# A change to a kernel

A Trainium2 kernel in raw Bass. Each change is traced through the code before it is run; then its result is given, and at the end why.

## The inputs

The reference program's inputs, by name, type and shape:

~~~text
x: float32 [3125, 16]
src: int32 [103125]
dst: int32 [103125]
edge_attr_16: float32 [103125, 16]
edge_type_90: int32 [103125]
edge_weight: float32 [103125]
L0_gnn_W1: float32 [16, 32]
L0_gnn_b1: float32 [32]
L0_gnn_W2: float32 [32, 16]
L0_gnn_b2: float32 [16]
L1_gnn_Ws: float32 [16, 16]
L1_gnn_Wa: float32 [1, 48]
L1_gnn_weight: float32 [30, 16, 16]
L1_gnn_w_comp: float32 [90, 30]
L2_gnn_weight: float32 [16]
L2_gnn_self_loop_weight: float32 []
L3_gnn_W_msg: float32 [16, 256]
L3_gnn_b_msg: float32 [256]
L3_gnn_W_attn: float32 [16, 256]
L3_gnn_b_attn: float32 [256]
~~~

## The kernel

This version passes the check below. Parts that the changes do not touch are left out, as marked.

~~~python
import concourse.bass as bass
from concourse import mybir
from contextlib import ExitStack
FP32 = mybir.dt.float32
BF16 = mybir.dt.bfloat16
I32 = mybir.dt.int32
U32 = mybir.dt.uint32
ALU = mybir.AluOpType
ACT = mybir.ActivationFunctionType
X = mybir.AxisListType.X
ds = bass.ds
DVE, PE, ACTE, SP = mybir.EngineType.DVE, mybir.EngineType.PE, mybir.EngineType.Activation, mybir.EngineType.SP
N, E, F, H1, R, B = 3125, 103125, 16, 32, 90, 30
P = 125
T = N // P
C = E // P
G = 3
GROUPS = C // G
GE = G * P
PARTS = 5
SLOTS = PARTS * G
TURNS = C // SLOTS
TE_PARTS = 2
STEPS = GROUPS + T
BLOCKS = STEPS // PARTS
SROWS = 100
SCOLS = STEPS // SROWS
FF = F * F
YW = F + 1
TB = 4
TBW = TB * P
NB = T // TB
EXTRA = STEPS - GROUPS
SPLIT_A, SPLIT_B = 5, E // 5
PIECE = 1875
PIECES = SPLIT_B // PIECE
KW = 6 * F + 3
NEG = -3.0e38
EPS = 1e-5
TINY = 1e-30
ROUND = 12582912.0
class Chain:
    def __init__(self, engine, sem):
        self.engine, self.sem, self.n = engine, sem, 0
    def __call__(self, ins):
        self.n += 1
        ins.then_inc(self.sem, 1)
        self.engine.wait_ge(self.sem, self.n)
class Trips(Chain):
    def __call__(self, ins):
        self.n += 16
        ins.then_inc(self.sem, 16)
        self.engine.wait_ge(self.sem, self.n)
class Signal:
    def __init__(self, sem, credit=0, base=0):
        self.sem, self.credit, self.base = sem, credit, base
    def give(self, engine):
        engine.sem_inc(self.sem, self.credit)
    def wait(self, engine, n):
        engine.wait_ge(self.sem, n + (self.credit + self.base))
    def on(self, ins):
        ins.then_inc(self.sem, 1)
class LoopChain:
    def __init__(self, engine, sem, turn, per_turn, base=0):
        self.engine, self.sem, self.value = engine, sem, turn * per_turn + base
    def __call__(self, ins):
        ins.then_inc(self.sem, 1)
        self.value = self.value + 1
        self.engine.wait_ge(self.sem, self.value)
class Carve:
    def __init__(self, arena):
        self.arena, self.at = arena, 0
# ... lines 73 to 86 left out
def build(nc, x, src_pc, dst_pc, dst_next_pc, src_flat, dst_flat, dst_prev_flat, group_ends, ef_pc, efT, type_pc,
          weight_pc, W1, b1, W2, b2, Ws, WaT, VT, wcompT, l2w, slw, Wmsg, bmsg, Wattn, battn, out):
    ctx = ExitStack()
    with ctx:
        def sb(name, shape, dt=FP32):
            return ctx.enter_context(nc.sbuf_tensor(name, shape, dt))
        def sem(name):
            return ctx.enter_context(nc.semaphore(name))
        def dram(name, shape, dt=FP32):
            return nc.dram_tensor(name, shape, dt, kind="Internal").ap()
# ... lines 97 to 102 left out
        ef_parts = dram("ef_parts", (KW, E), BF16)
        ident = sb("ident", [128, 128])
        iota = sb("iota", [128, 128])
        pcol = sb("pcol", [128, 1])
        step_base = sb("step_base", [P, STEPS])
        step_node = sb("step_node", [P, STEPS])
        step_dst = sb("step_dst", [P, STEPS * G, 2])
        src_i = sb("src_i", [P, C + SLOTS], I32)
        rel_idx = sb("rel_idx", [P, C + SLOTS], I32)
# ... lines 112 to 116 left out
        tab = sb("tab", [P, T, F])
        yn = sb("yn", [P, T, F])
# ... lines 119 to 121 left out
        cn = sb("cn", [P, T])
        b2_sb, l2w_sb, slw_sb = sb("b2_sb", [P, F]), sb("l2w_sb", [P, F]), sb("slw_sb", [P, 1])
        a2_row = sb("a2_row", [P, F])
        carry = sb("carry", [128, 2, GROUPS + 1])
        sched = sb("sched", [1, 2 * STEPS], I32)
        W6 = sb("W6", [KW, 2 * FF], BF16)
        ring = sb("ring", [P, SLOTS, YW])
# ... lines 129 to 131 left out
        both = wide[0:P, 0:2 * C * F].rearrange("p (h c f) -> p c h f", h=2, f=F)
        rows_of = edge_x[0:P, :].rearrange("p (c f) -> p c f", f=F)
        cut = Carve(edge_x)
# ... lines 135 to 146 left out
        ones = cut(1, P)
# ... lines 148 to 152 left out
        Macc = big[0:P, 0:(T + 1) * FF].rearrange("p (t w) -> p t w", w=FF)
        sums = big[0:P, :].rearrange("p (t i w) -> p t i w", i=F, w=2 * F)
        cut = Carve(big)
# ... lines 156 to 161 left out
        cut = Carve(msplit)
# ... lines 163 to 166 left out
        cut = Carve(msplit)
        SR = F * SPLIT_A
# ... lines 169 to 171 left out
        cut = Carve(work)
# ... lines 173 to 175 left out
        cut = Carve(work)
        S = cut(P, SLOTS, P)
# ... lines 178 to 183 left out
        ones16 = cut(P, C, dt=BF16)
        cut = Carve(work)
        efs = [cut(KW, GE, dt=BF16) for _ in range(2)]
        rows = [cut(128, GE) for _ in range(2)]
        at_b = cut.at
        e2 = cut(P, G, FF)
        run_max = cut(128, 2, GE)
        run_maxT = cut(P, G, FF)
        SE = [cut(P, G, P) for _ in range(2)]
        cut = Carve(work)
        cut.at = at_b
        ST = cut(P, GE, dt=BF16)
        SB = [cut(P, G, P) for _ in range(2)]
        em = [cut(P, G, F, 2 * F) for _ in range(2)]
        EP = [cut(P, G, F, 2 * F) for _ in range(2)]
        bank = ctx.enter_context(nc.psum_tensor("bank", [128, 8, 512], FP32))
        names = {}
        def ev(name):
            if name not in names:
                names[name] = sem(name)
            return names[name]
        PASSES = ["l0a", "l0b", "l1", "l2"]
        for n in ("inputs_dst", "inputs", "dve_chain", "pool_chain", "act_chain", "consts",
# ... lines 207 to 210 left out
                  "tab", "wrote",
                  "y_last_wrote", "f_in", "f_split", "f_out", "f_chain", "c_sum",
                  "var", "root",
                  "A_ef0", "A_ef1", "A_pen0", "A_pen1", "A_dve", "A_carry", "A_se", "A_tr", "A_trb",
                  "B_ef0", "B_ef1", "B_row0", "B_row1", "B_dve", "B_ex", "B_sc"):
            ev(n)
        s_slot = [sem(f"gathered_slot{k}") for k in range(SLOTS)]
        s_part = [sem(f"part_emptied{i}") for i in range(PARTS)]
# ... lines 219 to 224 left out
        TE_NO = {"l0a": 0, "l0b": 1, "l2": 2}
# ... lines 226 to 229 left out
        l3_rows = sem("l3_rows")
        A_w, A_scan = Signal(sem("A_w"), 2), Signal(sem("A_scan"), 2)
        A_e2, A_copy, A_sc, A_add = (Signal(sem(n), 1) for n in ("A_e2", "A_copy", "A_sc", "A_add"))
        B_w, B_st, B_p = Signal(sem("B_w"), 2), Signal(sem("B_st"), 2), Signal(sem("B_p"), 2)
        B_mg, B_em, B_d, B_add = (Signal(sem(n), 1) for n in ("B_mg", "B_em", "B_d", "B_add"))
        for n in ("settled", "parts_ready", "setup_free", "M_ready"):
            ev(n)
        N_FIRST, N_LOADS, N_TRIPS = 8, 18, 4
        block = ctx.enter_context(nc.Block())
        PASS_NO = {"l0a": 0, "l0b": 1, "l1": 2, "l2": 3, "l3": 4}
        TE_SLOTS = TE_PARTS * G
        def fetched_parts(p):
            return range(0 if p in ("l1", "l3") else TE_PARTS, PARTS)
        def settle(engine):
            engine.sem_inc(ev("settled"), 1)
        def scheduled(engine, first, n, greatest):
            return nc.values_load_multi_w_load_instructions(
                sched[0:1, ds(first, n)], engines=(engine,), min_val=0, max_val=greatest,
                skip_runtime_bounds_check_because="the schedule is clamped when it is computed")[1]
        def groups_of(engine, step, n):
            return scheduled(engine, step, n, GROUPS - 1)
        def tiles_of(engine, step, n):
            return scheduled(engine, step + STEPS, n, T)
        def fetches_before(p, part):
            return sum(TURNS for q in PASS_NO if PASS_NO[q] < PASS_NO[p] and part in fetched_parts(q))
        def parts_before(p, part):
            return (TURNS + 1) * sum(1 for q in PASS_NO if PASS_NO[q] < PASS_NO[p] and part in fetched_parts(q))
        @block.sync
        def _(sp):
# ... lines 259 to 275 left out
            with nc.allow_non_contiguous_dma(reason="edge layout to flat, once"):
# ... lines 277 to 289 left out
                for i in range(3):
                    sp.dma_start(ef_parts[6 * F + i:6 * F + i + 1, :].rearrange("u (p c) -> (u p) c", p=P), ones16).then_inc(ev("f_out"), 16)
            def slo_rows(p):
                with sp.Fori(0, TURNS) as it:
                    g_oh[p].wait(sp, it)
                    settle(sp)
                    sp.dma_start(slo_row, slo_dram[:, ds(it * (SLOTS * P), TE_SLOTS * P)].to_broadcast([P, TE_SLOTS * P])).then_inc(s_row, 16)
            for i, p in enumerate(("l0a", "l0b")):
                sp.wait_ge(ev("tab"), i + 1)
                sp.dma_start(table[i].rearrange("(t p) f -> p t f", p=P), tab[:]).then_inc(ev("wrote"), 16)
                slo_rows(p)
            def put_tile(t, par, count):
                y_copied.wait(sp, t + 1)
                settle(sp)
                dst = rel_table.rearrange("(t p r) w -> t p (r w)", p=P, r=R)[ds(t, 1), :, :].rearrange("u p w -> (u p) w")
                sp.dma_start(dst, Yt[par]).then_inc(y_wrote[par], 16)
# ... lines 306 to 310 left out
            with sp.Fori(0, PIECES) as it:
# ... lines 312 to 316 left out
                for j, i in enumerate((0, 0, 0, 1, 1, 2)):
                    sp.dma_start(ef_parts[j * F:(j + 1) * F, :].rearrange("i (a b) -> (i a) b", a=SPLIT_A)[:, ds(it * PIECE, PIECE)], f_parts[i]).then_inc(ev("f_out"), 16)
            sp.wait_ge(ev("tab"), 3)
            sp.dma_start(table[2].rearrange("(t p) f -> p t f", p=P), xn[:]).then_inc(ev("wrote"), 16)
            slo_rows("l2")
            sp.wait_ge(ev("tab"), 4)
            sp.dma_start(table[3].rearrange("(t p) f -> p t f", p=P), xn[:]).then_inc(ev("wrote"), 16)
            sp.wait_ge(ev("f_out"), 16 * (3 + 6 * PIECES))
            for ph, row_dram, rown, used, row_used, nrow in (("A", pen_dram, "pen", A_w, A_scan, 128), ("B", dst_flat, "row", B_w, B_st, P)):
                with sp.Fori(0, STEPS // 2) as it:
                    groups = groups_of(SP, it * 2, 2)
                    for sl, g in enumerate(groups):
                        used.wait(sp, it * 2 + sl - 1)
                        settle(sp)
                        sp.dma_start(efs[sl], ef_parts[:, ds(g * GE, GE)]).then_inc(ev(f"{ph}_ef{sl}"), 16)
                        row_used.wait(sp, it * 2 + sl - 1)
                        settle(sp)
                        sp.dma_start(rows[sl][0:nrow, :] if ph == "A" else rows[sl][0:nrow, :].bitcast(I32), row_dram[:, ds(g * GE, GE)].to_broadcast([nrow, GE])).then_inc(ev(f"{ph}_{rown}{sl}"), 16)
                (A_add if ph == "A" else B_add).wait(sp, STEPS)
            sp.wait_ge(ev("tab"), 5)
            sp.dma_start(out.rearrange("(t p) f -> p t f", p=P), xn[:]).then_inc(ev("wrote"), 16)
            sp.wait_ge(ev("wrote"), 80)
        @block.gpsimd
        def _(pool):
            do = Chain(pool, ev("pool_chain"))
            do(nc.gpsimd.iota(iota_i, pattern=[[1, 128]], base=0, channel_multiplier=0))
            nc.gpsimd.iota(sch_i[:, 0:SCOLS], pattern=[[SROWS, SCOLS]], base=0, channel_multiplier=1)
            do(nc.gpsimd.tensor_copy(iota[:], iota_i))
            do(nc.gpsimd.iota(iota_i, pattern=[[-1, 128]], base=0, channel_multiplier=1))
            do(nc.gpsimd.tensor_copy(ident[:], iota_i))
            for t, val in ((ones, 1.0), (ones16, 1.0), (src_i[:, C:], 0), (rel_idx[:, C:], 0)):
                nc.gpsimd.memset(t, val)
            nc.gpsimd.memset(carry[:], 0.0).then_inc(ev("consts"), 1)
            pool.wait_ge(ev("inputs"), 16 * N_LOADS)
            pool.wait_ge(ev("a2_ready"), 1)
            nc.gpsimd.tensor_tensor(ef_sb, ef_sb, a2_row[:].unsqueeze(1).to_broadcast([P, C, F]), ALU.mult).then_inc(ev("att_product"), 1)
            def gather(p, source, width, written, count):
                pool.wait_ge(written, count)
                with pool.Fori(0, TURNS) as it:
                    for part in fetched_parts(p):
                        pool.wait_ge(s_part[part], it + (parts_before(p, part) + 1))
                        settle(pool)
                        for k in range(part * G, (part + 1) * G):
                            pool.indirect_dma_start(
                                out=ring[:, k, 0:width], out_offset=None, in_=source,
                                in_offset=bass.IndirectOffsetOnAxis(ap=stage[:, k:k + 1].bitcast(U32), axis=0),
                            ).then_inc(s_slot[k], 16)
            gather("l0a", table[0], F, ev("wrote"), 16)
            gather("l0b", table[1], F, ev("wrote"), 32)
            pool.wait_ge(y_wrote[1], 16 + 16 * (T // 2))
            gather("l1", rel_table, YW, y_wrote[0], 16 + 16 * (T - T // 2))
            gather("l2", table[2], F, ev("wrote"), 48)
            gather("l3", table[3], F, ev("wrote"), 64)
            B_p.give(pool)
            with pool.Fori(0, STEPS // 2) as it:
                for sl in range(2):
                    pool.wait_ge(ev("B_ex"), it * 2 + sl + 1)
                    B_p.on(nc.gpsimd.tensor_tensor(EP[sl][:, :, :, F:2 * F], em[sl][:, :, :, F:2 * F], EP[sl][:, :, :, 0:F], ALU.mult))
        @block.scalar
        def _(act):
            copy = lambda o, i: nc.scalar.activation(o, i, ACT.Copy)
            def sqrt(ready, n, done):
                act.wait_ge(ev(ready), n)
                nc.scalar.activation(nt[1][:], nt[0][:], ACT.Sqrt).then_inc(ev(done), 1)
            def stage_first(p, idx):
                for part in fetched_parts(p):
                    c = part * G
                    copy(stage[:, c:c + G], idx[:, c:c + G]).then_inc(s_part[part], 1)
            def empty_part(p, it, part, idx):
                for k in range(part * G, (part + 1) * G):
                    act.wait_ge(s_slot[k], it * 16 + 16 * (fetches_before(p, part) + 1))
                c, col = part * G, it * SLOTS + part * G
                if p == "l1":
                    copy(att_src[:, ds(col, G)].unsqueeze(2), ring[:, c:c + G, F:F + 1])
                ins = copy(rows_of[:, ds(col, G), :], ring[:, c:c + G, 0:F])
                if p == "l3":
                    ins.then_inc(l3_rows, 1)
                copy(stage[:, c:c + G], idx[:, ds(col + SLOTS, G)]).then_inc(s_part[part], 1)
            def empty(p, idx):
                stage_first(p, idx)
                with act.Fori(0, TURNS) as it:
                    for part in fetched_parts(p):
                        empty_part(p, it, part, idx)
            act.wait_ge(ev("consts"), 1)
            act.wait_ge(ev("inputs_dst"), 16 * N_FIRST)
            act.wait_ge(ev("step_base_ready"), 1)
            with act.Fori(0, BLOCKS) as b:
                for j, g in enumerate(groups_of(ACTE, b * PARTS, PARTS)):
# ... lines 405 to 408 left out
            with nc.allow_non_contiguous_dma(reason="edge layout to flat, once"):
                act.wait_ge(ev("rel_ready"), 1)
                act.dma_start(rel_flat.rearrange("i r o -> r i o"), rel_sb.rearrange("r (i o) -> r i o", i=F)).then_inc(ev("setup_free"), 16)
                act.wait_ge(ev("setup_free"), 16)
                act.dma_start(Tall[:, :, 0:F], rel_flat.rearrange("i r o -> (i r) o").rearrange("(r i) o -> i r o", i=F)).then_inc(ev("setup_free"), 16)
            act.wait_ge(ev("tab"), 1)
            empty("l0a", src_i)
            act.wait_ge(ev("h_sum"), 1)
            nc.scalar.activation(hT[:, 0:NB * TBW].rearrange("p (b w) -> p b w", w=TBW), bank[0:H1, 0:NB, 0:TBW], ACT.Relu, bias=b1_sb)
            nc.scalar.activation(hT[:, NB * TBW:N], bank[0:H1, NB, 0:N - NB * TBW], ACT.Relu, bias=b1_sb).then_inc(ev("hT_ready"), 1)
            empty("l0b", src_i)
            sqrt("var", 1, "root")
            act.wait_ge(ev("x1T_ready"), 1)
            def source_tile(t, par):
                y_mm.wait(act, t - 1)
                y_src.on(copy(xTs[par], xT[:, ds(t * P, P)]))
            with act.Fori(0, T // 2) as it:
                for par in range(2):
                    source_tile(it * 2 + par, par)
            source_tile(T - 1, 0)
            act.wait_ge(ev("relidx_ready"), 1)
            empty("l1", rel_idx)
            sqrt("var", 2, "root")
# ... lines 432 to 434 left out
            def maxima(s):
                act.wait_ge(ev("A_trb"), s + 1)
                A_sc.wait(act, s)
                copy(run_maxT[:, 0:2, :], bank[0:P, 4, :].rearrange("p (g w) -> p g w", g=2))
                A_copy.on(copy(run_maxT[:, 2, :], bank[0:P, 5, 0:FF]))
            stage_first("l3", src_i)
            for part in range(PARTS):
                empty_part("l3", 0, part, src_i)
# ... lines 443 to 446 left out
            act.sem_inc(l3_rows, EXTRA)
            with act.Fori((TURNS - 1) * PARTS, STEPS) as s:
                maxima(s)
            with act.Fori(0, STEPS // 2) as it:
                for sl in range(2):
                    B_d.wait(act, it * 2 + sl + 1)
                    nc.scalar.activation(EP[sl][:, :, :, 0:F], EP[sl][:, :, :, 0:F], ACT.Exp).then_inc(ev("B_ex"), 1)
            sqrt("var", 4, "root")
        @block.vector
        def _(dve):
            do = Chain(dve, ev("dve_chain"))
# ... lines 458 to 460 left out
            def quotient(o, i):
                do(v.tensor_scalar(o, i, 1.0 / P, -(P - 1) / (2.0 * P), ALU.mult, ALU.add))
                do(v.tensor_scalar(o, o, ROUND, None, ALU.add))
                do(v.tensor_scalar(o, o, ROUND, None, ALU.subtract))
# ... lines 465 to 496 left out
            dve.wait_ge(ev("step_bc"), 1)
            v.tensor_scalar(step_base[:], bank[0:P, 3, 0:STEPS], -float(P), None, ALU.mult).then_inc(ev("step_base_ready"), 1)
            do(v.tensor_scalar(step_node[:], bank[0:P, 3, 0:STEPS], float(P), None, ALU.mult))
            do(v.tensor_scalar(step_node[:], step_node[:], pcol[0:P, :], None, ALU.add))
            def bct(ap):
                return ap.unsqueeze(2).to_broadcast([P, T, F])
            def bcf(ap):
                return ap.unsqueeze(1).to_broadcast([P, T, F])
            def onehots(b):
                v.tensor_tensor(S, iota[0:P, 0:P].unsqueeze(1).to_broadcast([P, SLOTS, P]),
                                step_dst[:, ds(b * SLOTS, SLOTS), 0:1].to_broadcast([P, SLOTS, P]), ALU.is_equal).then_inc(s_S, 1)
            def block_adds(p, b, tiles, width, link):
                dve.wait_ge(s_sum, b + (PASSES.index(p) * BLOCKS + 1))
                for j, t in enumerate(tiles):
                    at, got = nsum[:, ds(t, 1), 0:width], bank[0:P, 6, j * width:(j + 1) * width].unsqueeze(1)
                    link(v.tensor_tensor(at, got, at, ALU.add))
            WIDTH = {"l0a": F, "l0b": F, "l1": 2 * F, "l2": F}
            ADDS = PARTS
# ... lines 515 to 519 left out
                def source_onehot(it):
                    dve.wait_ge(s_row, it * 16 + 16 * (TE_NO[p] * TURNS + 1))
                    g_oh[p].on(v.tensor_scalar(oh, slo_row, pcol[0:P, :], None, ALU.is_equal))
# ... lines 523 to 572 left out
            def weigh(b, link):
                at = rows_of[:, ds(b * SLOTS, SLOTS), :]
                link(v.tensor_tensor(at, at, edge_w[:, ds(b * SLOTS, SLOTS)].unsqueeze(2).to_broadcast([P, SLOTS, F]), ALU.mult))
            def attend(b, link):
                c = ds(b * SLOTS, SLOTS)
                link(v.tensor_tensor(att_src[:, c], att_src[:, c], att[:, c], ALU.add))
                link(v.tensor_tensor(scaled[:, c, :], rows_of[:, c, :], att_src[:, c].unsqueeze(2).to_broadcast([P, SLOTS, F]), ALU.mult))
            def layernorm(i):
                do(v.tensor_reduce(nt[0][:], xn[:], X, ALU.add))
                do(v.tensor_scalar(nt[0][:], nt[0][:], 1.0 / F, None, ALU.mult))
                do(v.tensor_tensor(xn[:], xn[:], bct(nt[0][:]), ALU.subtract))
                do(v.tensor_tensor(yn[:], xn[:], xn[:], ALU.mult))
                do(v.tensor_reduce(nt[0][:], yn[:], X, ALU.add))
                v.tensor_scalar(nt[0][:], nt[0][:], 1.0 / F, EPS, ALU.mult, ALU.add).then_inc(ev("var"), 1)
                dve.wait_ge(ev("root"), i + 1)
                do(v.reciprocal(nt[2][:], nt[1][:]))
                return v.tensor_tensor(xn[:], xn[:], bct(nt[2][:]), ALU.mult)
            def split(source):
                fl = lambda ap: ap.rearrange("p t f -> p (t f)")
                do(v.tensor_copy(parts[:, 0, :], fl(source)))
                do(v.tensor_tensor(fl(yn[:]), fl(source), parts[:, 0, :], ALU.subtract))
                do(v.tensor_copy(parts[:, 1, :], fl(yn[:])))
                do(v.tensor_tensor(fl(yn[:]), fl(yn[:]), parts[:, 1, :], ALU.subtract))
                do(v.tensor_copy(parts[:, 2, :], fl(yn[:])))
            def take_xT(done):
                v.tensor_copy(xT[:, 0:NB * TBW].rearrange("p (b w) -> p b w", w=TBW), bank[0:F, 1:1 + NB, 0:TBW])
                v.tensor_copy(xT[:, NB * TBW:N], bank[0:F, 1 + NB, 0:N - NB * TBW]).then_inc(done, 1)
# ... lines 600 to 603 left out
            def degree_onehots(it, par):
                deg_used.wait(dve, it - 1)
                c = ds(it * SLOTS, SLOTS)
                for o, place, w in ((hi_oh, d_hi, T), (lo_oh, d_lo, P)):
                    ins = v.tensor_tensor(o[par], iota[0:P, 0:w].unsqueeze(1).to_broadcast([P, SLOTS, w]),
                                          place[:, c].unsqueeze(2).to_broadcast([P, SLOTS, w]), ALU.is_equal)
                deg_made.on(ins)
# ... lines 611 to 656 left out
            v.tensor_tensor(tab[:], bank[0:P, 7, 0:T * F].rearrange("p (t w) -> p t w", w=F), bct(dinv[:]), ALU.mult).then_inc(ev("tab"), 1)
# ... lines 658 to 674 left out
            def take_tile(t, par, it):
                y_mm.wait(dve, t + 1)
                dve.wait_ge(y_wrote[par], it * 16 + 16)
                y_copied.on(v.tensor_copy(Yt[par].rearrange("p (b w) -> p b w", b=3), bank[0:P, 3 * par:3 * par + 3, 0:R * YW // 3]))
# ... lines 679 to 698 left out
            do(v.tensor_tensor(xn[:], xn[:], yn[:], ALU.add))
            layernorm(1).then_inc(ev("tab"), 1)
            dve.wait_ge(ev("tab"), 3)
            dve.wait_ge(ev("f_out"), 16 * (3 + 6 * PIECES))
            split(xn[:])
# ... lines 704 to 711 left out
            do(v.tensor_tensor(xn[:], xn[:], yn[:], ALU.add))
            layernorm(2).then_inc(ev("tab"), 1)
            do(v.memset(Macc, 0.0))
            def onehot(o, s, which):
                return v.tensor_tensor(o, iota[0:P, 0:P].unsqueeze(1).to_broadcast([P, G, P]),
                                       step_dst[:, ds(s * G, G), which:which + 1].to_broadcast([P, G, P]), ALU.is_equal)
# ... lines 718 to 720 left out
            def a_product(s, sl, g):
                dve.wait_ge(l3_rows, s + 1)
                A_w.wait(dve, s + 1)
                xs = rows_of[:, ds(g * G, G), :].unsqueeze(3)
                v.tensor_tensor(e2[:, 0:2, :].rearrange("p g (i o) -> p g i o", i=F), bank[0:P, 0, :].rearrange("p (g i o) -> p g i o", g=2, i=F), xs[:, 0:2].to_broadcast([P, 2, F, F]), ALU.mult)
                A_e2.on(v.tensor_tensor(e2[:, 2, :].rearrange("p (i o) -> p i o", i=F), bank[0:P, 1, 0:FF].rearrange("p (i o) -> p i o", i=F), xs[:, 2].to_broadcast([P, F, F]), ALU.mult))
                onehot(SE[sl], s, 1).then_inc(ev("A_se"), 1)
            def a_scan(s, sl, row_count, g):
                dve.wait_ge(ev(f"A_pen{sl}"), row_count)
                dve.wait_ge(ev("A_tr"), s + 1)
                for half in range(2):
                    ins = v.tensor_tensor_scan(run_max[:, half, :], rows[sl], bank[:, 2 + half, 0:GE], carry[:, half, ds(g, 1)], ALU.add, ALU.max)
                A_scan.on(ins)
                A_scan.wait(dve, s + 1)
                v.tensor_copy(carry[:, :, ds(g + 1, 1)], run_max[:, :, GE - 1:GE]).then_inc(ev("A_carry"), 1)
                dve.wait_ge(ev("A_carry"), s + 1)
            def a_add(s, sl, t):
                A_add.wait(dve, s)
                A_sc.wait(dve, s + 1)
                A_add.on(v.tensor_tensor(Macc[:, ds(t, 1), :], bank[0:P, 6 + sl, 0:FF].unsqueeze(1), Macc[:, ds(t, 1), :], ALU.add))
            groups = groups_of(DVE, 0, 2)
            a_product(0, 0, groups[0])
            a_scan(0, 0, 16, groups[0])
            a_product(1, 1, groups[1])
            with dve.Fori(0, STEPS // 2 - 1) as it:
                groups, tiles = groups_of(DVE, it * 2 + 1, 3), tiles_of(DVE, it * 2, 2)
                for j, sl in enumerate((1, 0)):
                    s = it * 2 + (j + 1)
                    a_scan(s, sl, it * 16 + (16 if sl else 32), groups[j])
                    a_product(s + 1, 1 - sl, groups[j + 1])
                    a_add(s - 1, 1 - sl, tiles[j])
            a_scan(STEPS - 1, 1, 16 * (STEPS // 2), groups_of(DVE, STEPS - 1, 1)[0])
            for s, t in zip((STEPS - 2, STEPS - 1), tiles_of(DVE, STEPS - 2, 2)):
                a_add(s, s % 2, t)
            A_add.wait(dve, STEPS)
            do(v.tensor_copy(M16[0], Macc))
            do(v.tensor_tensor(M16[1], Macc, M16[0], ALU.subtract))
# ... lines 758 to 762 left out
            def b_front(s, sl, row_count, g):
                dve.wait_ge(ev(f"B_row{sl}"), row_count)
                B_mg.wait(dve, s)
                B_st.on(v.tensor_scalar(ST, rows[sl][0:P, :].bitcast(I32), step_node[:, ds(s, 1)], None, ALU.is_equal))
                onehot(SB[sl], s, 0)
                B_w.wait(dve, s + 1)
                B_p.wait(dve, s - 1)
                xs = rows_of[:, ds(g * G, G), :].unsqueeze(3)
                B_em.on(v.tensor_tensor(em[sl], bank[0:P, 0:3, :].rearrange("p g (i w) -> p g i w", i=F), xs.to_broadcast([P, G, F, 2 * F]), ALU.mult))
                B_em.wait(dve, s + 1)
                B_mg.wait(dve, s + 1)
                v.tensor_tensor(EP[sl][:, 0:2, :, 0:F], em[sl][:, 0:2, :, 0:F], bank[0:P, 3, :].rearrange("p (g i o) -> p g i o", g=2, i=F), ALU.subtract)
                B_d.on(v.tensor_tensor(EP[sl][:, 2, :, 0:F], em[sl][:, 2, :, 0:F], bank[0:P, 4, 0:FF].rearrange("p (i o) -> p i o", i=F), ALU.subtract))
            def b_add(s, sl, t):
                B_add.wait(dve, s)
                dve.wait_ge(ev("B_sc"), s + 1)
                B_add.on(v.tensor_tensor(sums[:, ds(t, 1), :, :], bank[0:P, 5 + sl, :].rearrange("p (u i w) -> p u i w", u=1, i=F), sums[:, ds(t, 1), :, :], ALU.add))
            for s, g in enumerate(groups_of(DVE, 0, 2)):
                b_front(s, s, 16, g)
# ... lines 782 to 795 left out
            do(v.tensor_tensor(xn[:], xn[:], yn[:], ALU.add))
            layernorm(3).then_inc(ev("tab"), 1)
        @block.tensor
        def _(pe):
# ... lines 800 to 806 left out
            pe.wait_ge(ev("step_row"), 1)
            mm(bank[0:P, 3, 0:STEPS], ones, step_row[0:1, STEPS:2 * STEPS], start=True, stop=True).then_inc(ev("step_bc"), 1)
            def summed(p, b):
                width = 2 * F if p == "l1" else F
                source = both if p == "l1" else both[:, :, 0:1, :]
                pe.wait_ge(s_S, b + (PASSES.index(p) * BLOCKS + 1))
                for j, g in enumerate(groups_of(PE, b * PARTS, PARTS)):
                    for k in range(G):
                        ins = mm(bank[0:P, 6, j * width:(j + 1) * width], S[:, j * G + k, :],
                                 source[:, ds(g * G + k, 1), :, :].rearrange("p u h f -> p (u h) f"), start=(k == 0), stop=(k == G - 1))
                ins.then_inc(s_sum, 1)
            def count(it, par, first=False, last=False):
                deg_made.wait(pe, it + 1)
                for k in range(SLOTS):
                    ins = mm(bank[0:P, 6, 0:T], lo_oh[par][:, k, :], hi_oh[par][:, k, :], start=(first and k == 0), stop=(last and k == SLOTS - 1))
                deg_used.on(ins)
# ... lines 823 to 835 left out
                def turn(it):
                    for i in range(TE_PARTS):
                        if i == 0:
                            g_oh[p].wait(pe, it + 1)
                        g_pick[p][i].wait(pe, it)
                        for k in range(G):
                            for q in range(3):
                                ins = mm(bank[0:P, i * G + k, 0:T * F], oh[:, (i * G + k) * P:(i * G + k + 1) * P], parts[:, q, :], start=(q == 0), stop=(q == 2))
                        ins.then_inc(s_te[i], 1)
# ... lines 845 to 853 left out
            def transpose_nodes(src, done):
                for t in range(T):
                    ins = nc.tensor.transpose(bank[0:F, 1 + t // TB, (t % TB) * P:(t % TB + 1) * P], src[:, t, :], idn)
                ins.then_inc(done, 1)
# ... lines 858 to 880 left out
            def relation_tile(t, par):
                y_src.wait(pe, t + 1)
                y_copied.wait(pe, t - 1)
                w = R * YW // 3
                for b in range(3):
                    ins = mm(bank[0:P, 3 * par + b, 0:w], xTs[par], Tall.rearrange("i r w -> i (r w)")[:, b * w:(b + 1) * w], start=True, stop=True)
                y_mm.on(ins)
# ... lines 888 to 896 left out
            Wa = W6[:].rearrange("k (i c o) -> k i c o", i=F, c=2)[:, :, 0, :]
            def a_weights(s, sl, ef_count):
                pe.wait_ge(ev(f"A_ef{sl}"), ef_count)
                A_e2.wait(pe, s)
                for k in range(G):
                    ins = mm(bank[0:P, k // 2, (k % 2) * FF:(k % 2 + 1) * FF], efs[sl][:, k * P:(k + 1) * P], Wa, start=True, stop=True)
                A_w.on(ins)
            def a_transpose(s):
                A_e2.wait(pe, s + 1)
                A_scan.wait(pe, s)
                for half in range(2):
                    for k in range(G):
                        ins = nc.tensor.transpose(bank[:, 2 + half, k * P:(k + 1) * P], e2[:, k, half * 128:(half + 1) * 128], idn)
                ins.then_inc(ev("A_tr"), 1)
            def a_back(s):
                A_scan.wait(pe, s + 1)
                A_copy.wait(pe, s)
                for half in range(2):
                    for k in range(G):
                        c0 = (k % 2) * FF + half * 128
                        ins = nc.tensor.transpose(bank[0:P, 4 + k // 2, c0:c0 + 128], run_max[:, half, k * P:(k + 1) * P], ident[:])
                ins.then_inc(ev("A_trb"), 1)
            def a_sum(s, sl):
                A_copy.wait(pe, s + 1)
                pe.wait_ge(ev("A_se"), s + 1)
                A_add.wait(pe, s - 1 if not isinstance(s, int) else max(s - 1, 0))
                for k in range(G):
                    ins = mm(bank[0:P, 6 + sl, 0:FF], SE[sl][:, k, :], run_maxT[:, k, :], start=(k == 0), stop=(k == G - 1))
                A_sc.on(ins)
            a_weights(0, 0, 16)
            a_transpose(0)
            a_weights(1, 1, 16)
            a_back(0)
            a_sum(0, 0)
            with pe.Fori(0, STEPS // 2 - 1) as it:
                for sl in (1, 0):
                    s = it * 2 + (1 if sl else 2)
                    a_transpose(s)
                    a_weights(s + 1, 1 - sl, it * 16 + 32)
                    a_back(s)
                    a_sum(s, sl)
            a_transpose(STEPS - 1)
            a_back(STEPS - 1)
            a_sum(STEPS - 1, 1)
            A_add.wait(pe, STEPS)
            pe.wait_ge(ev("M_ready"), 1)
            B_w.give(pe)
            B_mg.give(pe)
            def b_front(s, sl, ef_count, t):
                pe.wait_ge(ev(f"B_ef{sl}"), ef_count)
                B_em.wait(pe, s)
                for k in range(G):
                    ins = mm(bank[0:P, k, :], efs[sl][:, k * P:(k + 1) * P], W6[:], start=True, stop=True)
                B_w.on(ins)
                B_st.wait(pe, s + 1)
                B_d.wait(pe, s)
                for k in range(G):
                    for q in range(2):
                        ins = mm(bank[0:P, 3 + k // 2, (k % 2) * FF:(k % 2 + 1) * FF], ST[:, k * P:(k + 1) * P], M16[q][:, ds(t, 1), :].rearrange("p u w -> p (u w)"), start=(q == 0), stop=(q == 1))
                B_mg.on(ins)
            def b_sum(s, sl):
                B_p.wait(pe, s + 1)
                B_add.wait(pe, s - 1 if not isinstance(s, int) else max(s - 1, 0))
                for k in range(G):
                    ins = mm(bank[0:P, 5 + sl, :], SB[sl][:, k, :], EP[sl][:, k, :, :].rearrange("p i w -> p (i w)"), start=(k == 0), stop=(k == G - 1))
                ins.then_inc(ev("B_sc"), 1)
            tiles = tiles_of(PE, 0, 3)
            b_front(0, 0, 16, tiles[0])
            b_front(1, 1, 16, tiles[1])
# ... lines 966 to 977 left out
def kernel(**inputs):
# ... lines 979 to 982 left out
    def by_column(e):
        return np.ascontiguousarray(np.moveaxis(e.reshape(C, P, *e.shape[1:]), 0, 1))
# ... lines 985 to 1002 left out
    for name, v in laid.items():
        v = np.ascontiguousarray(v)
        arrays[f"in_{name}"] = v
        args.append(nc.dram_tensor(f"in_{name}", v.shape, mybir.dt.from_np(v.dtype), kind="ExternalInput").ap())
    out = nc.dram_tensor("out_0", (N, F), FP32, kind="ExternalOutput").ap()
# ... lines 1008 to 1010 left out
~~~

## The check

Each version is built for the chip and then run in the instruction-level simulator with its race detector on. The run must end, and the outputs must be finite and agree with the reference within bounds. A version can fail by a data race, a semaphore race, a deadlock, NaN or inf, wrong values, a read of memory that it has not written, or a refusal by the build. The simulator fills memory that was never written with NaN and refuses most reads of bytes that still belong to an earlier tile.

## Change 1, to the kernel above

~~~diff
--- before.py
+++ after.py
@@ -122,6 +122,7 @@
         cn = sb("cn", [P, T])
         b2_sb, l2w_sb, slw_sb = sb("b2_sb", [P, F]), sb("l2w_sb", [P, F]), sb("slw_sb", [P, 1])
         a2_row = sb("a2_row", [P, F])
+        warm, one_col = sb("warm", [P, 1]), sb("one_col", [P, 1])
         carry = sb("carry", [128, 2, GROUPS + 1])
         sched = sb("sched", [1, 2 * STEPS], I32)
         W6 = sb("W6", [KW, 2 * FF], BF16)
@@ -186,14 +187,15 @@
         efs = [cut(KW, GE, dt=BF16) for _ in range(2)]
         rows = [cut(128, GE) for _ in range(2)]
         at_b = cut.at
-        e2 = cut(P, G, FF)
-        run_max = cut(128, 2, GE)
+        e2 = [cut(P, G, FF) for _ in range(2)]
+        run_max = [cut(128, 2, GE) for _ in range(2)]
         run_maxT = cut(P, G, FF)
         SE = [cut(P, G, P) for _ in range(2)]
         cut = Carve(work)
         cut.at = at_b
         ST = cut(P, GE, dt=BF16)
         SB = [cut(P, G, P) for _ in range(2)]
+        distance = [t[:].rearrange("p t f -> p (t f)")[:, 0:GE].rearrange("p (g e) -> p g e", g=G) for t in (tab, yn)]
         em = [cut(P, G, F, 2 * F) for _ in range(2)]
         EP = [cut(P, G, F, 2 * F) for _ in range(2)]
         bank = ctx.enter_context(nc.psum_tensor("bank", [128, 8, 512], FP32))
@@ -211,8 +213,8 @@
                   "tab", "wrote",
                   "y_last_wrote", "f_in", "f_split", "f_out", "f_chain", "c_sum",
                   "var", "root",
-                  "A_ef0", "A_ef1", "A_pen0", "A_pen1", "A_dve", "A_carry", "A_se", "A_tr", "A_trb",
-                  "B_ef0", "B_ef1", "B_row0", "B_row1", "B_dve", "B_ex", "B_sc"):
+                  "A_ef0", "A_ef1", "A_pen0", "A_pen1", "A_carry", "A_se", "A_tr", "A_trb",
+                  "B_ef0", "B_ef1", "B_row0", "B_row1", "B_ex", "B_dist", "B_sb"):
             ev(n)
         s_slot = [sem(f"gathered_slot{k}") for k in range(SLOTS)]
         s_part = [sem(f"part_emptied{i}") for i in range(PARTS)]
@@ -230,6 +232,7 @@
         l3_rows = sem("l3_rows")
         A_w, A_scan = Signal(sem("A_w"), 2), Signal(sem("A_scan"), 2)
         A_e2, A_copy, A_sc, A_add = (Signal(sem(n), 1) for n in ("A_e2", "A_copy", "A_sc", "A_add"))
+        B_sc = Signal(sem("B_sc"), 2)
         B_w, B_st, B_p = Signal(sem("B_w"), 2), Signal(sem("B_st"), 2), Signal(sem("B_p"), 2)
         B_mg, B_em, B_d, B_add = (Signal(sem(n), 1) for n in ("B_mg", "B_em", "B_d", "B_add"))
         for n in ("settled", "parts_ready", "setup_free", "M_ready"):
@@ -323,15 +326,24 @@
             sp.dma_start(table[3].rearrange("(t p) f -> p t f", p=P), xn[:]).then_inc(ev("wrote"), 16)
             sp.wait_ge(ev("f_out"), 16 * (3 + 6 * PIECES))
             for ph, row_dram, rown, used, row_used, nrow in (("A", pen_dram, "pen", A_w, A_scan, 128), ("B", dst_flat, "row", B_w, B_st, P)):
-                with sp.Fori(0, STEPS // 2) as it:
-                    groups = groups_of(SP, it * 2, 2)
-                    for sl, g in enumerate(groups):
-                        used.wait(sp, it * 2 + sl - 1)
-                        settle(sp)
-                        sp.dma_start(efs[sl], ef_parts[:, ds(g * GE, GE)]).then_inc(ev(f"{ph}_ef{sl}"), 16)
-                        row_used.wait(sp, it * 2 + sl - 1)
-                        settle(sp)
-                        sp.dma_start(rows[sl][0:nrow, :] if ph == "A" else rows[sl][0:nrow, :].bitcast(I32), row_dram[:, ds(g * GE, GE)].to_broadcast([nrow, GE])).then_inc(ev(f"{ph}_{rown}{sl}"), 16)
+                def features(s, sl, g):
+                    used.wait(sp, s - 1)
+                    settle(sp)
+                    sp.dma_start(efs[sl], ef_parts[:, ds(g * GE, GE)]).then_inc(ev(f"{ph}_ef{sl}"), 16)
+                def row(s, sl, g):
+                    row_used.wait(sp, s - 1)
+                    settle(sp)
+                    at = rows[sl][0:nrow, :]
+                    sp.dma_start(at if ph == "A" else at.bitcast(I32), row_dram[:, ds(g * GE, GE)].to_broadcast([nrow, GE])).then_inc(ev(f"{ph}_{rown}{sl}"), 16)
+                for s, g in enumerate(groups_of(SP, 0, 2)):
+                    features(s, s, g)
+                with sp.Fori(0, STEPS // 2 - 1) as it:
+                    groups = groups_of(SP, it * 2, 4)
+                    for sl in range(2):
+                        row(it * 2 + sl, sl, groups[sl])
+                        features(it * 2 + (sl + 2), sl, groups[sl + 2])
+                for sl, g in enumerate(groups_of(SP, STEPS - 2, 2)):
+                    row(STEPS - 2 + sl, sl, g)
                 (A_add if ph == "A" else B_add).wait(sp, STEPS)
             sp.wait_ge(ev("tab"), 5)
             sp.dma_start(out.rearrange("(t p) f -> p t f", p=P), xn[:]).then_inc(ev("wrote"), 16)
@@ -344,7 +356,7 @@
             do(nc.gpsimd.tensor_copy(iota[:], iota_i))
             do(nc.gpsimd.iota(iota_i, pattern=[[-1, 128]], base=0, channel_multiplier=1))
             do(nc.gpsimd.tensor_copy(ident[:], iota_i))
-            for t, val in ((ones, 1.0), (ones16, 1.0), (src_i[:, C:], 0), (rel_idx[:, C:], 0)):
+            for t, val in ((ones, 1.0), (ones16, 1.0), (one_col[:], 1.0), (src_i[:, C:], 0), (rel_idx[:, C:], 0)):
                 nc.gpsimd.memset(t, val)
             nc.gpsimd.memset(carry[:], 0.0).then_inc(ev("consts"), 1)
             pool.wait_ge(ev("inputs"), 16 * N_LOADS)
@@ -447,10 +459,18 @@
             act.sem_inc(l3_rows, EXTRA)
             with act.Fori((TURNS - 1) * PARTS, STEPS) as s:
                 maxima(s)
+            nc.scalar.activation(warm[:], pcol[0:P, :], ACT.Exp, scale=0.0)
             with act.Fori(0, STEPS // 2) as it:
                 for sl in range(2):
                     B_d.wait(act, it * 2 + sl + 1)
                     nc.scalar.activation(EP[sl][:, :, :, 0:F], EP[sl][:, :, :, 0:F], ACT.Exp).then_inc(ev("B_ex"), 1)
+                    B_sc.wait(act, it * 2 + sl - 1)
+                    for k in range(G):
+                        one = ds(it * (2 * G) + (sl * G + k), 1)
+                        ins = nc.scalar.activation(distance[sl][:, k, :], iota[0:P, 0:P], ACT.Abs, scale=-1.0, bias=step_dst[:, one, 0:1].rearrange("p a b -> p (a b)"))
+                    ins.then_inc(ev("B_dist"), 1)
+                    act.wait_ge(ev("B_dist"), it * 2 + sl + 1)
+                    nc.scalar.activation(SB[sl], distance[sl], ACT.Relu, scale=-1.0, bias=one_col[:]).then_inc(ev("B_sb"), 1)
             sqrt("var", 4, "root")
         @block.vector
         def _(dve):
@@ -722,36 +742,43 @@
                 dve.wait_ge(l3_rows, s + 1)
                 A_w.wait(dve, s + 1)
                 xs = rows_of[:, ds(g * G, G), :].unsqueeze(3)
-                v.tensor_tensor(e2[:, 0:2, :].rearrange("p g (i o) -> p g i o", i=F), bank[0:P, 0, :].rearrange("p (g i o) -> p g i o", g=2, i=F), xs[:, 0:2].to_broadcast([P, 2, F, F]), ALU.mult)
-                A_e2.on(v.tensor_tensor(e2[:, 2, :].rearrange("p (i o) -> p i o", i=F), bank[0:P, 1, 0:FF].rearrange("p (i o) -> p i o", i=F), xs[:, 2].to_broadcast([P, F, F]), ALU.mult))
-                onehot(SE[sl], s, 1).then_inc(ev("A_se"), 1)
+                v.tensor_tensor(e2[sl][:, 0:2, :].rearrange("p g (i o) -> p g i o", i=F), bank[0:P, 0, :].rearrange("p (g i o) -> p g i o", g=2, i=F), xs[:, 0:2].to_broadcast([P, 2, F, F]), ALU.mult)
+                A_e2.on(v.tensor_tensor(e2[sl][:, 2, :].rearrange("p (i o) -> p i o", i=F), bank[0:P, 1, 0:FF].rearrange("p (i o) -> p i o", i=F), xs[:, 2].to_broadcast([P, F, F]), ALU.mult))
             def a_scan(s, sl, row_count, g):
                 dve.wait_ge(ev(f"A_pen{sl}"), row_count)
                 dve.wait_ge(ev("A_tr"), s + 1)
                 for half in range(2):
-                    ins = v.tensor_tensor_scan(run_max[:, half, :], rows[sl], bank[:, 2 + half, 0:GE], carry[:, half, ds(g, 1)], ALU.add, ALU.max)
+                    ins = v.tensor_tensor_scan(run_max[sl][:, half, :], rows[sl], bank[:, 2 + half, 0:GE], carry[:, half, ds(g, 1)], ALU.add, ALU.max)
                 A_scan.on(ins)
                 A_scan.wait(dve, s + 1)
-                v.tensor_copy(carry[:, :, ds(g + 1, 1)], run_max[:, :, GE - 1:GE]).then_inc(ev("A_carry"), 1)
+                v.tensor_copy(carry[:, :, ds(g + 1, 1)], run_max[sl][:, :, GE - 1:GE]).then_inc(ev("A_carry"), 1)
                 dve.wait_ge(ev("A_carry"), s + 1)
+            def a_onehot(s, sl):
+                onehot(SE[sl], s, 1).then_inc(ev("A_se"), 1)
             def a_add(s, sl, t):
                 A_add.wait(dve, s)
                 A_sc.wait(dve, s + 1)
                 A_add.on(v.tensor_tensor(Macc[:, ds(t, 1), :], bank[0:P, 6 + sl, 0:FF].unsqueeze(1), Macc[:, ds(t, 1), :], ALU.add))
-            groups = groups_of(DVE, 0, 2)
+            def a_step(s, sl, row_count, g, g_ahead=None, t_before=None):
+                a_scan(s, sl, row_count, g)
+                if g_ahead is not None:
+                    a_product(s + 2, sl, g_ahead)
+                a_onehot(s, sl)
+                if t_before is not None:
+                    a_add(s - 1, 1 - sl, t_before)
+            groups = groups_of(DVE, 0, 3)
             a_product(0, 0, groups[0])
-            a_scan(0, 0, 16, groups[0])
             a_product(1, 1, groups[1])
-            with dve.Fori(0, STEPS // 2 - 1) as it:
-                groups, tiles = groups_of(DVE, it * 2 + 1, 3), tiles_of(DVE, it * 2, 2)
+            a_step(0, 0, 16, groups[0], groups[2])
+            with dve.Fori(0, STEPS // 2 - 2) as it:
+                groups, tiles = groups_of(DVE, it * 2 + 1, 4), tiles_of(DVE, it * 2, 2)
                 for j, sl in enumerate((1, 0)):
-                    s = it * 2 + (j + 1)
-                    a_scan(s, sl, it * 16 + (16 if sl else 32), groups[j])
-                    a_product(s + 1, 1 - sl, groups[j + 1])
-                    a_add(s - 1, 1 - sl, tiles[j])
-            a_scan(STEPS - 1, 1, 16 * (STEPS // 2), groups_of(DVE, STEPS - 1, 1)[0])
-            for s, t in zip((STEPS - 2, STEPS - 1), tiles_of(DVE, STEPS - 2, 2)):
-                a_add(s, s % 2, t)
+                    a_step(it * 2 + (j + 1), sl, it * 16 + (16 if sl else 32), groups[j], groups[j + 2], tiles[j])
+            groups, tiles = groups_of(DVE, STEPS - 3, 3), tiles_of(DVE, STEPS - 4, 4)
+            for j in range(3):
+                s = STEPS - 3 + j
+                a_step(s, s % 2, 16 * (s // 2 + 1), groups[j], groups[2] if j == 0 else None, tiles[j])
+            a_add(STEPS - 1, 1, tiles[3])
             A_add.wait(dve, STEPS)
             do(v.tensor_copy(M16[0], Macc))
             do(v.tensor_tensor(M16[1], Macc, M16[0], ALU.subtract))
@@ -764,7 +791,6 @@
                 dve.wait_ge(ev(f"B_row{sl}"), row_count)
                 B_mg.wait(dve, s)
                 B_st.on(v.tensor_scalar(ST, rows[sl][0:P, :].bitcast(I32), step_node[:, ds(s, 1)], None, ALU.is_equal))
-                onehot(SB[sl], s, 0)
                 B_w.wait(dve, s + 1)
                 B_p.wait(dve, s - 1)
                 xs = rows_of[:, ds(g * G, G), :].unsqueeze(3)
@@ -775,7 +801,7 @@
                 B_d.on(v.tensor_tensor(EP[sl][:, 2, :, 0:F], em[sl][:, 2, :, 0:F], bank[0:P, 4, 0:FF].rearrange("p (i o) -> p i o", i=F), ALU.subtract))
             def b_add(s, sl, t):
                 B_add.wait(dve, s)
-                dve.wait_ge(ev("B_sc"), s + 1)
+                B_sc.wait(dve, s + 1)
                 B_add.on(v.tensor_tensor(sums[:, ds(t, 1), :, :], bank[0:P, 5 + sl, :].rearrange("p (u i w) -> p u i w", u=1, i=F), sums[:, ds(t, 1), :, :], ALU.add))
             for s, g in enumerate(groups_of(DVE, 0, 2)):
                 b_front(s, s, 16, g)
@@ -901,20 +927,20 @@
                 for k in range(G):
                     ins = mm(bank[0:P, k // 2, (k % 2) * FF:(k % 2 + 1) * FF], efs[sl][:, k * P:(k + 1) * P], Wa, start=True, stop=True)
                 A_w.on(ins)
-            def a_transpose(s):
+            def a_transpose(s, sl):
                 A_e2.wait(pe, s + 1)
                 A_scan.wait(pe, s)
                 for half in range(2):
                     for k in range(G):
-                        ins = nc.tensor.transpose(bank[:, 2 + half, k * P:(k + 1) * P], e2[:, k, half * 128:(half + 1) * 128], idn)
+                        ins = nc.tensor.transpose(bank[:, 2 + half, k * P:(k + 1) * P], e2[sl][:, k, half * 128:(half + 1) * 128], idn)
                 ins.then_inc(ev("A_tr"), 1)
-            def a_back(s):
+            def a_back(s, sl):
                 A_scan.wait(pe, s + 1)
                 A_copy.wait(pe, s)
                 for half in range(2):
                     for k in range(G):
                         c0 = (k % 2) * FF + half * 128
-                        ins = nc.tensor.transpose(bank[0:P, 4 + k // 2, c0:c0 + 128], run_max[:, half, k * P:(k + 1) * P], ident[:])
+                        ins = nc.tensor.transpose(bank[0:P, 4 + k // 2, c0:c0 + 128], run_max[sl][:, half, k * P:(k + 1) * P], ident[:])
                 ins.then_inc(ev("A_trb"), 1)
             def a_sum(s, sl):
                 A_copy.wait(pe, s + 1)
@@ -923,24 +949,30 @@
                 for k in range(G):
                     ins = mm(bank[0:P, 6 + sl, 0:FF], SE[sl][:, k, :], run_maxT[:, k, :], start=(k == 0), stop=(k == G - 1))
                 A_sc.on(ins)
+            def a_step(s, sl, ef_count=None, ahead=True, before=True):
+                if before:
+                    a_sum(s - 1, 1 - sl)
+                if ahead:
+                    a_transpose(s + 1, 1 - sl)
+                a_back(s, sl)
+                if ef_count is not None:
+                    a_weights(s + 3, 1 - sl, ef_count)
             a_weights(0, 0, 16)
-            a_transpose(0)
+            a_transpose(0, 0)
             a_weights(1, 1, 16)
-            a_back(0)
-            a_sum(0, 0)
-            with pe.Fori(0, STEPS // 2 - 1) as it:
-                for sl in (1, 0):
-                    s = it * 2 + (1 if sl else 2)
-                    a_transpose(s)
-                    a_weights(s + 1, 1 - sl, it * 16 + 32)
-                    a_back(s)
-                    a_sum(s, sl)
-            a_transpose(STEPS - 1)
-            a_back(STEPS - 1)
+            a_weights(2, 0, 32)
+            a_step(0, 0, 32, before=False)
+            with pe.Fori(0, STEPS // 2 - 2) as it:
+                for j, sl in enumerate((1, 0)):
+                    a_step(it * 2 + (j + 1), sl, it * 16 + 48)
+            a_step(STEPS - 3, 1)
+            a_step(STEPS - 2, 0)
+            a_step(STEPS - 1, 1, ahead=False)
             a_sum(STEPS - 1, 1)
             A_add.wait(pe, STEPS)
             pe.wait_ge(ev("M_ready"), 1)
             B_w.give(pe)
+            B_sc.give(pe)
             B_mg.give(pe)
             def b_front(s, sl, ef_count, t):
                 pe.wait_ge(ev(f"B_ef{sl}"), ef_count)
@@ -956,10 +988,11 @@
                 B_mg.on(ins)
             def b_sum(s, sl):
                 B_p.wait(pe, s + 1)
+                pe.wait_ge(ev("B_sb"), s + 1)
                 B_add.wait(pe, s - 1 if not isinstance(s, int) else max(s - 1, 0))
                 for k in range(G):
                     ins = mm(bank[0:P, 5 + sl, :], SB[sl][:, k, :], EP[sl][:, k, :, :].rearrange("p i w -> p (i w)"), start=(k == 0), stop=(k == G - 1))
-                ins.then_inc(ev("B_sc"), 1)
+                B_sc.on(ins)
             tiles = tiles_of(PE, 0, 3)
             b_front(0, 0, 16, tiles[0])
             b_front(1, 1, 16, tiles[1])
~~~

### Trace

1. Hunks in diff order.
   - `warm`, `one_col`: new [P,1] fp32 SBUF tensors.
   - `e2`, `run_max` become two-slot lists in the `work` carve. `distance` gives [P,3,125] views over `tab` and `yn`.
   - Semaphore names: `A_dve`, `B_dve` dropped, `B_dist`, `B_sb` added, and `B_sc` becomes a `Signal` with credit 2.
   - SP: loads are split into `features` (two steps ahead) and `row`.
   - Pool: memset of `one_col`.
   - ACT: a warm Exp, then Abs and Relu per B step, writing `distance[sl]` and `SB[sl]`.
   - DVE: phase A is restructured into `a_step`; the B one-hot is removed; `b_add` waits on `B_sc` as a Signal.
   - PE: phase A is restructured, `B_sc.give(pe)` added, and `b_sum` waits on `B_sb`.

2. Constants: C=825, GROUPS=275, GE=375, STEPS=300, T=25, TURNS=55. Space after `at_b`, in fp32 per partition: A now takes 2·768 + 2·750 + 768 + 750 = 4554. The unchanged B carve takes about 188 + 750 + 3072 + 3072 = 7082. Both start at `at_b`, so A still ends below B. The standalone growth is two single columns. `distance` needs 375 of the 400 floats in `tab` and `yn`.

3. DVE phase A indices. Prologue: products 0 and 1, then `a_step(0)` with product 2. The loop has 148 trips. At it=0, s=1,2, groups[j+2] are steps 3,4, and tiles are 0,1. At it=70, s=141,142 and products are 143,144. At it=147, s=295,296 and products are 297,298; groups start at 295, four of them. The tail does s=297 (product 299, slot 1), 298 and 299. Tiles from 296 give adds 296, 297, 298, then 299. Pen counts: s=1 needs 16, s=2 needs 32, s=297 needs 16·149; each equals 16·(s//2+1).

4. PE phase A indices. Weights 0,1,2 come first, then `a_step(0,0,32)` emits weights 3 on slot 1, whose second load makes `A_ef1` 32. In the loop, s=1 emits weights 4 on slot 0 at 48 (its third load), and s=2 emits weights 5 on slot 1 at 48. At it=147 weights 298 and 299 need 16·150=2400, exactly 150 loads per slot. Sums 0..298 come inside steps and `a_sum(STEPS - 1, 1)` last.

5. SP. Features 0,1 precede 149 trips of row(2it+sl), features(2it+sl+2); the last trip gives rows 296,297 and features 298,299. The tail issues rows 298,299. Features(s) waits for weights(s-2) through `used.wait(sp, s - 1)`, and row(s) waits for the consumer at s-2, so neither slot is overwritten while being read. The nested functions are called inside the same pass of the outer `for`, so `ph` and `used` are current.

6. Can phase A lock up? DVE scan(s) needs transpose(s), which PE issues in step s-1 after sum(s-2). Transpose(s) needs product(s), done in DVE step s-2, and scan(s-1). Product(s+2) needs weights(s+2), issued in PE step s-1 after back(s-1); that weight load needs product(s+1), from DVE step s-1. Add(s-1) in DVE step s needs sum(s-1), at the head of PE step s, which needs the one-hot for s-1, already made. SP's features(s+3) sits behind row(s+1), which needs only scan(s-1). `l3_rows` for product(s+2) must reach s+3: the printed part empties five before the loop, and 275+25=300 covers the last. The interleave with `maxima` is left out. No dependence seen points to a later step, and those within a step form no cycle.

7. Are the double buffers overwritten early? `e2[sl]` for s+2 is written after `dve.wait_ge(ev("A_tr"), s + 1)`, so transpose(s) has read it. `run_max[sl]` for s replaces s-2, read by back(s-2). Transpose(s) follows sum(s-2), which waits `A_copy.wait(pe, s + 1)` for its step; that copy waited `A_trb`. So scan(s), after transpose(s), comes after that read. `SE[sl]` for s follows add(s-2) in DVE step s-1, which waited `A_sc` for sum(s-2).

8. PSUM banks. Weights(s+3) write banks 0,1 after `A_e2.wait(pe, s)` with its own step, hence after product(s+2) read them. Transpose(s+1) writes banks 2,3 after scan(s). Back(s) writes 4,5 after copy s-1. Sum(s) writes 6+sl after add(s-2). No pair of engines meets unordered in a bank, which the Trainium skill's PSUM page makes a hardware error.

9. A loop edge: sum(0) is now called with a register-valued s, so the clamp to 0 is bypassed. The value is it·2+0-1+credit 1 = 0 at it=0, a wait for at least 0. It is always met. Bank 6 has no earlier phase A sum there to protect. A target of 0 gives the wait no reason to hang.

10. B one-hot arithmetic. The Abs gives |step_dst - iota|, and the Relu gives max(0, 1 - distance). For integer values below 2^24 this is 1 at equality and 0 otherwise, matching `onehot(SB[sl], s, 0)`; column 0 is kept by `0:1`. The column index it·6+sl·3+k equals s·3+k, last 899 of 900. The bias slice is [P,1] after the rearrange, fp32 in SBUF. The Trainium skill's ScalarE page allows a [128,1] pointer bias and says cheap functions such as relu and abs are in every table set, so no wrong-table result follows. The creation of `step_dst` is partly left out; its integer content follows from the equality test it served.

11. First writers of the new operands. `one_col` is memset by Pool before the `carry` memset that signals `consts`; each Pool core takes instructions in order and the last completes on all cores, and ACT waits for `consts`. `pcol` was read by DVE in setup long before; `warm` is written and never read. `distance[sl]` is fully written by three Abs, and ACT waits on `B_dist`, incremented by the last of them in a strict FIFO, before the Relu reads it.

12. Does `distance` clobber a live `tab` or `yn`? `tab` goes to DRAM with `wrote` counts 16 and 32, which gathers l0a and l0b await; ACT later waits for those gathers. `yn` is last printed in `layernorm(2)`, whose reads are chained before DVE reaches `B_d`, and ACT waits `B_d` first. After B, DVE's next `yn` use follows the last add, which needs sum(299), which needs `B_sb` 300. The code between the B loop and `layernorm(3)` is left out.

13. `SB[sl]` reuse: at step s ACT waits `B_sc` value at least s-1+2, so s-1 sums are done, including s-2. At s=0 the target is 1 and the PE credit of 2 meets it. That sum had also waited `B_sb` for s-2, so `distance[sl]` is free. The A bytes under `SB` are dead, since `B_d` follows `A_add.wait(dve, STEPS)`. `b_add(0)` waits for 3, the credit plus one sum.

14. Can phase B lock up? ACT step s waits for sum(s-2), which needs Pool s-2, `B_sb` s-2 and add(s-4); Exp(s) itself is issued before that wait. DVE front(s) waits Pool only up to s-2. SP's features(s+2) wait for front(s)'s weights, which need em(s-1) and not row(s+1). The PE and DVE B loops are left out, but the printed bodies give no backward dependence. `EP` is still protected by the preceding add.

15. Weighing: no printed line yields a fault. The riskiest new access is ACT's write of `SB[sl]`, moved from DVE; it is closed by `B_sc.wait(act, it * 2 + sl - 1)` together with `pe.wait_ge(ev("B_sb"), s + 1)`. The remaining doubt is the left-out uses of `yn` and the zero-valued register wait. The forecast is a pass.

Verdict before the run: it passes the check (chance of passing: 86 in 100).

### Result

The version passed the check.

## Why change 1 passed

A near version failed with a data race:

~~~text
PsumBankConflict: PSUM bank conflict (core 0): DVE READ(bank) and the earlier PE WRITE(bank) both use PSUM bank 1, partitions 0-31, and nothing orders them: the earlier instruction is PE instruction #7611 and engine DVE is only synchronized with PE instructions through #7605.
Prior Instruction I-5679 :  PE Matmult out=[dt.float32@bank_set+896:[[4096, 125], [1, 128]]] in=[dt.float32@ident_set:[[128, 128], [1, 128]], dt.float32@work_set+3287:[[8300, 128], [1, 125]]] start_tensor_calc=True stop_tensor_calc=True is_transpose=True tile_size=(128, 128) tile_position=(0, 0)  update:S[A_trb]++1
[cut]
~~~

From that version to this one (the hunks that bear on the fault; 6 others are left out):

~~~diff
--- before.py
+++ after.py
@@ -450,5 +449,5 @@
                 A_sc.wait(act, s)
                 copy(run_maxT[:, 0:2, :], bank[0:P, 4, :].rearrange("p (g w) -> p g w", g=2))
-                A_copy.on(copy(run_maxT[:, 2, :], bank[0:P, 1, FF:2 * FF]))
+                A_copy.on(copy(run_maxT[:, 2, :], bank[0:P, 5, 0:FF]))
             stage_first("l3", src_i)
             for part in range(PARTS):
@@ -941,6 +940,6 @@
                 for half in range(2):
                     for k in range(G):
-                        at = (bank[0:P, 4, k * FF:(k + 1) * FF] if k < 2 else bank[0:P, 1, FF:2 * FF])[:, half * 128:(half + 1) * 128]
-                        ins = nc.tensor.transpose(at, run_max[sl][:, half, k * P:(k + 1) * P], ident[:])
+                        c0 = (k % 2) * FF + half * 128
+                        ins = nc.tensor.transpose(bank[0:P, 4 + k // 2, c0:c0 + 128], run_max[sl][:, half, k * P:(k + 1) * P], ident[:])
                 ins.then_inc(ev("A_trb"), 1)
             def a_sum(s, sl):
@@ -949,22 +948,23 @@
                 A_add.wait(pe, s - 1 if not isinstance(s, int) else max(s - 1, 0))
                 for k in range(G):
-                    ins = mm(bank[0:P, 6, sl * FF:(sl + 1) * FF], SE[sl][:, k, :], run_maxT[:, k, :], start=(k == 0), stop=(k == G - 1))
+                    ins = mm(bank[0:P, 6 + sl, 0:FF], SE[sl][:, k, :], run_maxT[:, k, :], start=(k == 0), stop=(k == G - 1))
                 A_sc.on(ins)
             def a_step(s, sl, ef_count=None, ahead=True, before=True):
+                if before:
+                    a_sum(s - 1, 1 - sl)
                 if ahead:
                     a_transpose(s + 1, 1 - sl)
+                a_back(s, sl)
                 if ef_count is not None:
-                    a_weights(s + 2, sl, ef_count)
-                if before:
-                    a_sum(s - 1, 1 - sl)
-                a_back(s, sl)
+                    a_weights(s + 3, 1 - sl, ef_count)
             a_weights(0, 0, 16)
             a_transpose(0, 0)
             a_weights(1, 1, 16)
+            a_weights(2, 0, 32)
             a_step(0, 0, 32, before=False)
             with pe.Fori(0, STEPS // 2 - 2) as it:
                 for j, sl in enumerate((1, 0)):
-                    a_step(it * 2 + (j + 1), sl, it * 16 + (32 if sl else 48))
-            a_step(STEPS - 3, 1, 16 * (STEPS // 2))
+                    a_step(it * 2 + (j + 1), sl, it * 16 + 48)
+            a_step(STEPS - 3, 1)
             a_step(STEPS - 2, 0)
             a_step(STEPS - 1, 1, ahead=False)
~~~

The easiest place to break is PSUM bank sharing once phase A runs ahead. DVE's `a_product(s + 2, sl, g_ahead)` may run as soon as `A_w.wait(dve, s + 1)` is met for that step, with no wait on `a_back(s, sl)`, so the two may overlap. That is safe because the products read banks 0 and 1, while `bank[0:P, 4 + k // 2, c0:c0 + 128]` puts the back transposes in banks 4 and 5. `A_copy.wait(pe, s)` guards those banks against ACT's copy. Weights(s+3) reuse banks 0 and 1 only after `A_e2` shows product(s+2) done.

The near version sent the third back transpose to `bank[0:P, 1, FF:2 * FF]` and issued `a_weights(s + 2, sl, ef_count)` before `a_back(s, sl)`. The message shows this: offset 896 is bank 1, column 384, which is FF + 128, and the instruction updates `A_trb`. The DVE read is likely product(2) against back(0): with `before=False` six transposes follow weights(2), matching #7605 to #7611.

Disjoint columns do not help. The message applies the rule per bank and partitions, and the Trainium skill's PSUM page states it per bank × quadrant. The new issue order alone, with bank 1 kept, would still leave product(s+2) unordered with back(s) (not run).

On a chip. No chip run of this version is shown, and a pass in the simulator leaves that open.

The trace in hindsight. Step 8 decided it: it lists banks 0,1 for weights and products, 2,3 for forward transposes, 4,5 for back transposes and 6+sl for sums, each with its wait, which is the separation the near version lacked. Step 15 named ACT's write of `SB[sl]` as riskiest; the near run shows the PSUM banks were the place that broke. The pass settles, for the simulator, the zero-valued register wait of step 9 and the uses of `yn` in step 12. Steps 6, 12 and 14 rested partly on left-out lines (the `maxima` interleave, the code before `layernorm(3)`, the B loops), and step 10 on the unseen making of `step_dst`.

To carry over. When a pipelined PSUM loop is given more lookahead, list for each bank every engine that touches it, whatever the columns, and find the wait between each pair that the new order lets overlap.
